# Reordering of the one-time setup: load order on the scalar queue, clearing of the value tiles, and filling of the ones rows of the key stack

A Trainium2 kernel in raw Bass, reviewed for correctness before it was run.

## The reference

~~~python
import numpy as np
import jax
import jax.numpy as jnp
def _softmax(x, axis=-1):
    return jax.nn.softmax(x, axis=axis)
def _gelu(x):
    return jax.nn.gelu(x, approximate=True)
def _silu(x):
    return jax.nn.silu(x)
def _sigmoid(x):
    return jax.nn.sigmoid(x)
def _layernorm(x, axis=-1, eps=1e-05):
    m = jnp.mean(x, axis=axis, keepdims=True)
    v = jnp.var(x, axis=axis, keepdims=True)
    return (x - m) / jnp.sqrt(v + eps)
def _scatter_add(tgt, idx, src, axis=0):
    return tgt.at[idx].add(src)
def _segment_sum(src, seg, n):
    return jax.ops.segment_sum(src, seg, n)
kernel_name = 'mk_prb_d2_jaxref_r8_4e878e'
def setup_inputs(seed: int=0):
    np.random.seed(seed)
    _w = jnp.asarray
    def _L0_attn_setup():
        import jax, jax.numpy as jnp
        import numpy as np
        B, T, D = (2, 256, 128)
        H = 16
        HD = D // H
        DL = 64
        NR = 64
        EPS = 1.1920929e-07
        def _rms_norm(x, w):
            ms = jnp.mean(jnp.square(x), axis=-1, keepdims=True)
            return x * jax.lax.rsqrt(ms + EPS) * w
        key = jax.random.key(seed)
        ks = jax.random.split(key, 10)
        s = 0.02
        return {'x': jax.random.normal(ks[0], (B, T, D), dtype=jnp.float32), 'W_DQ': jax.random.normal(ks[1], (DL, HD), dtype=jnp.float32) * s, 'W_UQ': jax.random.normal(ks[2], (HD, DL), dtype=jnp.float32) * s, 'W_DKV': jax.random.normal(ks[3], (2 * DL, HD), dtype=jnp.float32) * s, 'W_UKV': jax.random.normal(ks[4], (2 * HD, 2 * DL), dtype=jnp.float32) * s, 'W_QR': jax.random.normal(ks[5], (NR, HD), dtype=jnp.float32) * s, 'W_KR': jax.random.normal(ks[6], (NR, HD), dtype=jnp.float32) * s, 'W_O': jax.random.normal(ks[7], (HD, HD), dtype=jnp.float32) * s, 'q_norm_w': jnp.ones((HD,), dtype=jnp.float32), 'k_norm_w': jnp.ones((HD,), dtype=jnp.float32)}
    _L0_attn_in = _L0_attn_setup()
    def _L0_ffn_setup():
        import jax, jax.numpy as jnp
        import numpy as np
        DIM = 128
        def _reference_tuple_inner(x, W_r, W_k, W_v, mu_r, mu_k):
            B, T, C = x.shape
            x_prev = jnp.concatenate([jnp.zeros((B, 1, C), x.dtype), x[:, :-1, :]], axis=1)
            xr = mu_r * x + (1.0 - mu_r) * x_prev
            xk = mu_k * x + (1.0 - mu_k) * x_prev
            r = jax.nn.sigmoid(jnp.einsum('btc,dc->btd', xr, W_r))
            k = jnp.einsum('btc,dc->btd', xk, W_k)
            k_act = jnp.square(jax.nn.relu(k))
            out = r * jnp.einsum('btc,dc->btd', k_act, W_v)
            new_state = x[:, -1, :]
            return (out, new_state)
        key = jax.random.key(seed)
        ks = jax.random.split(key, 6)
        B, T, C = (8, 256, DIM)
        x = jax.random.normal(ks[0], (B, T, C), dtype=jnp.float32)
        s = 1.0 / np.sqrt(C)
        W_r = jax.random.uniform(ks[1], (C, C), jnp.float32, -s, s)
        W_k = jax.random.uniform(ks[2], (C, C), jnp.float32, -s, s)
        W_v = jax.random.uniform(ks[3], (C, C), jnp.float32, -s, s)
        mu_r = jax.random.uniform(ks[4], (C,), jnp.float32)
        mu_k = jax.random.uniform(ks[5], (C,), jnp.float32)
        return {'x': x, 'W_r': W_r, 'W_k': W_k, 'W_v': W_v, 'mu_r': mu_r, 'mu_k': mu_k}
    _L0_ffn_in = _L0_ffn_setup()
    def _L1_attn_setup():
        import jax, jax.numpy as jnp
        import numpy as np
        HEADS = 16
        PHI = (1.0 + np.sqrt(5.0)) / 2.0
        def phi_bias(L):
            pos = jnp.arange(L, dtype=jnp.float32) * PHI % 1.0
            dist = jnp.abs(pos[:, None] - pos[None, :])
            return jnp.log(jnp.exp(-dist) + 1e-08)
        key = jax.random.key(seed)
        k1, k2, k3, k4 = jax.random.split(key, 4)
        B, L, D = (2, 256, 128)
        x = jax.random.normal(k1, (B, L, D), dtype=jnp.float32)
        w_qkv = jax.random.normal(k2, (D, 3 * D), dtype=jnp.float32) * D ** (-0.5)
        w_proj = jax.random.normal(k3, (D, D), dtype=jnp.float32) * D ** (-0.5)
        b_proj = jax.random.normal(k4, (D,), dtype=jnp.float32) * 0.01
        return {'x': x, 'w_qkv': w_qkv, 'w_proj': w_proj, 'b_proj': b_proj}
    _L1_attn_in = _L1_attn_setup()
    def _L1_ffn_setup():
        import jax, jax.numpy as jnp
        import numpy as np
        TOP_K = 32
        TEMPERATURE = 1.0
        PARAM_SCALE = 0.02
        def _compose_weight(logits, A, B):
            vals, idx = jax.lax.top_k(logits, TOP_K)
            w = jax.nn.softmax(vals / TEMPERATURE)
            A_sel = A[idx]
            B_sel = B[idx]
            return jnp.einsum('k,kir,kro->io', w, A_sel, B_sel)
        key = jax.random.key(seed)
        ks = jax.random.split(key, 7)
        B, S, D, F, P, R = (2, 128, 128, 512, 32, 64)
        x = jax.random.normal(ks[0], (B, S, D), dtype=jnp.float32)
        fc1_A = jax.random.normal(ks[1], (P, D, R), dtype=jnp.float32) * PARAM_SCALE
        fc1_B = jax.random.normal(ks[2], (P, R, F), dtype=jnp.float32) * PARAM_SCALE
        fc2_A = jax.random.normal(ks[3], (P, F, R), dtype=jnp.float32) * PARAM_SCALE
        fc2_B = jax.random.normal(ks[4], (P, R, D), dtype=jnp.float32) * PARAM_SCALE
        fc1_logits = jax.random.normal(ks[5], (P,), dtype=jnp.float32)
        fc2_logits = jax.random.normal(ks[6], (P,), dtype=jnp.float32)
        return {'x': x, 'fc1_A': fc1_A, 'fc1_B': fc1_B, 'fc2_A': fc2_A, 'fc2_B': fc2_B, 'fc1_logits': fc1_logits, 'fc2_logits': fc2_logits}
    _L1_ffn_in = _L1_ffn_setup()
    _d = {'L0_attn_x': _L0_attn_in['x'], 'L0_attn_W_DQ': _L0_attn_in['W_DQ'], 'L0_attn_W_UQ': _L0_attn_in['W_UQ'], 'L0_attn_W_DKV': _L0_attn_in['W_DKV'], 'L0_attn_W_UKV': _L0_attn_in['W_UKV'], 'L0_attn_W_QR': _L0_attn_in['W_QR'], 'L0_attn_W_KR': _L0_attn_in['W_KR'], 'L0_attn_W_O': _L0_attn_in['W_O'], 'L0_attn_q_norm_w': _L0_attn_in['q_norm_w'], 'L0_attn_k_norm_w': _L0_attn_in['k_norm_w'], 'L0_ffn_W_r': _L0_ffn_in['W_r'], 'L0_ffn_W_k': _L0_ffn_in['W_k'], 'L0_ffn_W_v': _L0_ffn_in['W_v'], 'L0_ffn_mu_r': _L0_ffn_in['mu_r'], 'L0_ffn_mu_k': _L0_ffn_in['mu_k'], 'L1_attn_w_qkv': _L1_attn_in['w_qkv'], 'L1_attn_w_proj': _L1_attn_in['w_proj'], 'L1_attn_b_proj': _L1_attn_in['b_proj'], 'L1_ffn_fc1_A': _L1_ffn_in['fc1_A'], 'L1_ffn_fc1_B': _L1_ffn_in['fc1_B'], 'L1_ffn_fc2_A': _L1_ffn_in['fc2_A'], 'L1_ffn_fc2_B': _L1_ffn_in['fc2_B'], 'L1_ffn_fc1_logits': _L1_ffn_in['fc1_logits'], 'L1_ffn_fc2_logits': _L1_ffn_in['fc2_logits']}
    _x0 = _d['L0_attn_x']
    _d['L0_attn_x'] = jax.random.normal(jax.random.fold_in(jax.random.key(seed), 1), (16, 512, 128), dtype=_x0.dtype)
    del _x0
    return _d
def reference(L0_attn_x, L0_attn_W_DQ, L0_attn_W_UQ, L0_attn_W_DKV, L0_attn_W_UKV, L0_attn_W_QR, L0_attn_W_KR, L0_attn_W_O, L0_attn_q_norm_w, L0_attn_k_norm_w, L0_ffn_W_r, L0_ffn_W_k, L0_ffn_W_v, L0_ffn_mu_r, L0_ffn_mu_k, L1_attn_w_qkv, L1_attn_w_proj, L1_attn_b_proj, L1_ffn_fc1_A, L1_ffn_fc1_B, L1_ffn_fc2_A, L1_ffn_fc2_B, L1_ffn_fc1_logits, L1_ffn_fc2_logits):
    def _L0_attn_ref(x, W_DQ, W_UQ, W_DKV, W_UKV, W_QR, W_KR, W_O, q_norm_w, k_norm_w):
        import jax, jax.numpy as jnp
        import numpy as np
        B, T, D = (2, 256, 128)
        H = 16
        HD = D // H
        DL = 64
        NR = 64
        EPS = 1.1920929e-07
        def _rms_norm(x, w):
            ms = jnp.mean(jnp.square(x), axis=-1, keepdims=True)
            return x * jax.lax.rsqrt(ms + EPS) * w
        b, t, d = x.shape
        scale = HD ** (-0.5)
        xh = x.reshape(b, t, H, HD).transpose(0, 2, 1, 3)
        c_q = jnp.einsum('bhtd,ld->bhtl', xh, W_DQ)
        q_c = jnp.einsum('bhtl,dl->bhtd', c_q, W_UQ)
        q_c_norm = _rms_norm(q_c, q_norm_w)
        q_r = jnp.einsum('bhtd,rd->bhtr', q_c_norm, W_QR)
        q = jnp.concatenate([q_c_norm, q_r], axis=-1)
        c_kv = jnp.einsum('bhtd,ld->bhtl', xh, W_DKV)
        kv = jnp.einsum('bhtl,dl->bhtd', c_kv, W_UKV)
        k_c, v_c = (kv[..., :HD], kv[..., HD:])
        k_c_norm = _rms_norm(k_c, k_norm_w)
        k_r = jnp.einsum('bhtd,rd->bhtr', xh, W_KR)
        k = jnp.concatenate([k_c_norm, k_r], axis=-1)
        scores = jnp.einsum('bhqd,bhkd->bhqk', q, k) * scale
        causal = jnp.triu(jnp.full((t, t), -jnp.inf, dtype=scores.dtype), k=1)
        attn = jax.nn.softmax(scores + causal, axis=-1)
        ctx = jnp.einsum('bhqk,bhkd->bhqd', attn, v_c)
        out = jnp.einsum('bhtd,od->bhto', ctx, W_O)
        return out.transpose(0, 2, 1, 3).reshape(b, t, d)
    def _L0_ffn_ref(x, W_r, W_k, W_v, mu_r, mu_k):
        import jax, jax.numpy as jnp
        import numpy as np
        DIM = 128
        def _reference_tuple_inner(x, W_r, W_k, W_v, mu_r, mu_k):
            B, T, C = x.shape
            x_prev = jnp.concatenate([jnp.zeros((B, 1, C), x.dtype), x[:, :-1, :]], axis=1)
            xr = mu_r * x + (1.0 - mu_r) * x_prev
            xk = mu_k * x + (1.0 - mu_k) * x_prev
            r = jax.nn.sigmoid(jnp.einsum('btc,dc->btd', xr, W_r))
            k = jnp.einsum('btc,dc->btd', xk, W_k)
            k_act = jnp.square(jax.nn.relu(k))
            out = r * jnp.einsum('btc,dc->btd', k_act, W_v)
            new_state = x[:, -1, :]
            return (out, new_state)
        return _reference_tuple_inner(x, W_r, W_k, W_v, mu_r, mu_k)[0]
    def _L1_attn_ref(x, w_qkv, w_proj, b_proj):
        import jax, jax.numpy as jnp
        import numpy as np
        HEADS = 16
        PHI = (1.0 + np.sqrt(5.0)) / 2.0
        def phi_bias(L):
            pos = jnp.arange(L, dtype=jnp.float32) * PHI % 1.0
            dist = jnp.abs(pos[:, None] - pos[None, :])
            return jnp.log(jnp.exp(-dist) + 1e-08)
        B, L, D = x.shape
        H = HEADS
        Dh = D // H
        scale = Dh ** (-0.5)
        qkv = (x @ w_qkv).reshape(B, L, 3, H, Dh)
        q = jnp.transpose(qkv[:, :, 0], (0, 2, 1, 3))
        k = jnp.transpose(qkv[:, :, 1], (0, 2, 1, 3))
        v = jnp.transpose(qkv[:, :, 2], (0, 2, 1, 3))
        attn = jnp.einsum('bhid,bhjd->bhij', q, k) * scale
        attn = attn + phi_bias(L)[None, None]
        attn = jax.nn.softmax(attn, axis=-1)
        out = jnp.einsum('bhij,bhjd->bhid', attn, v)
        out = jnp.transpose(out, (0, 2, 1, 3)).reshape(B, L, D)
        return out @ w_proj + b_proj
    def _L1_ffn_ref(x, fc1_A, fc1_B, fc2_A, fc2_B, fc1_logits, fc2_logits):
        import jax, jax.numpy as jnp
        import numpy as np
        TOP_K = 32
        TEMPERATURE = 1.0
        PARAM_SCALE = 0.02
        def _compose_weight(logits, A, B):
            vals, idx = jax.lax.top_k(logits, TOP_K)
            w = jax.nn.softmax(vals / TEMPERATURE)
            A_sel = A[idx]
            B_sel = B[idx]
            return jnp.einsum('k,kir,kro->io', w, A_sel, B_sel)
        W1 = _compose_weight(fc1_logits, fc1_A, fc1_B)
        W2 = _compose_weight(fc2_logits, fc2_A, fc2_B)
        h = jax.nn.gelu(jnp.einsum('bsd,df->bsf', x, W1))
        return jnp.einsum('bsf,fd->bsd', h, W2)
    x = L0_attn_x
    xn = _layernorm(x, axis=-1)
    x = x + _L0_attn_ref(xn, L0_attn_W_DQ, L0_attn_W_UQ, L0_attn_W_DKV, L0_attn_W_UKV, L0_attn_W_QR, L0_attn_W_KR, L0_attn_W_O, L0_attn_q_norm_w, L0_attn_k_norm_w) + _L0_ffn_ref(xn, L0_ffn_W_r, L0_ffn_W_k, L0_ffn_W_v, L0_ffn_mu_r, L0_ffn_mu_k)
    xn = _layernorm(x, axis=-1)
    x = x + _L1_attn_ref(xn, L1_attn_w_qkv, L1_attn_w_proj, L1_attn_b_proj) + _L1_ffn_ref(xn, L1_ffn_fc1_A, L1_ffn_fc1_B, L1_ffn_fc2_A, L1_ffn_fc2_B, L1_ffn_fc1_logits, L1_ffn_fc2_logits)
    return x
_drawn_inputs = setup_inputs
def setup_inputs(seed=0):
    import zlib
    import numpy as np
    out = dict(_drawn_inputs(seed))
    spreads = {'L0_attn_q_norm_w': (1.0, 0.6), 'L0_attn_k_norm_w': (1.0, 0.6)}
    factors = {'L0_attn_W_DQ': 8.0,
     'L0_attn_W_UQ': 8.0,
     'L0_attn_W_DKV': 8.0,
     'L0_attn_W_UKV': 8.0,
     'L0_attn_W_QR': 8.0,
     'L0_attn_W_KR': 8.0,
     'L0_attn_W_O': 8.0,
     'L0_ffn_W_r': 3.145,
     'L0_ffn_mu_r': 6.176,
     'L1_attn_b_proj': 37.015,
     'L1_ffn_fc1_A': 8.0,
     'L1_ffn_fc1_B': 8.0,
     'L1_ffn_fc2_A': 8.0,
     'L1_ffn_fc2_B': 8.0,
     'L1_ffn_fc1_logits': 8.0,
     'L1_ffn_fc2_logits': 8.0,
     'L1_attn_w_qkv': 3.125,
     'L1_attn_w_proj': 3.155}
    for name, (base, spread) in spreads.items():
        noise = np.random.default_rng([zlib.crc32(name.encode()), seed]).standard_normal(out[name].shape)
        drawn = base * np.exp(spread * noise) if base else spread * noise
        out[name] = jnp.asarray(drawn.astype(out[name].dtype))
    for name, factor in factors.items():
        out[name] = (out[name] * factor).astype(out[name].dtype)
    return out
~~~

## The kernel before

This version passed the check below.

Parts that the change does not touch are left out, as marked.

~~~python
from contextlib import ExitStack
import concourse.bass as bass
from concourse import mybir
F32 = mybir.dt.float32
BF16 = mybir.dt.bfloat16
ALU = mybir.AluOpType
ACT = mybir.ActivationFunctionType
AX_X = mybir.AxisListType.X
P = 128
NB, T, D = 16, 512, 128
H, HD = 16, 8
NT = T // P
G = 4
NG = H // G
FF = 512
NF = FF // P
PRIM, RANK = 32, 64
NC = PRIM * RANK // P
VW = 32
SCALE = float(HD) ** -0.5
LN_EPS = 1e-5
RMS_EPS = 1.1920929e-07
NEG = -1e30
GELU_C, GELU_K = 0.7978845608028654, 0.044715
Q_PARTS = (0, 0, 1, 0, 1, 2)
K_PARTS = (0, 1, 0, 2, 1, 0)
TERMS = len(Q_PARTS)
POOL_HEADS = 2
MROW = 96
KROWS = MROW + 2
FIRST, LAST = -2, NB
STEADY, PAIRS = 2, 6
PACKS = {
# ... lines 34 to 37 left out
TILES = [[(p, pack, tile) for p, pack in enumerate(PACKS[layer]) for tile in pack] for layer in range(2)]
PACK_ROWS = len(PACKS[0])
EXPS = [len(PACKS[layer]) for layer in range(2)]
# ... lines 41 to 46 left out
WORK_USES = {
# ... lines 48 to 56 left out
OTHER_WORK = {
# ... lines 58 to 61 left out
USES = [sorted(((n, use[2]) for n, use in WORK_USES[layer].items()), key=lambda n: WORK_USES[layer][n[0]][0])
# ... lines 63 to 90 left out
def run_bodies(eng, layer, body):
# ... lines 92 to 96 left out
    for n in range(STEADY + 2 * PAIRS, LAST + 1):
        body(Body(layer, n))
def wait(eng, sem, value):
    if not isinstance(value, int) or value > 0:
        eng.wait_ge(sem, value)
def wait_apart(eng, sem, value, passed):
    if not isinstance(value, int):
        eng.wait_ge(sem, value)
        eng.sem_inc(passed, 1)
    elif value > 0:
        eng.wait_ge(sem, value)
def build(nc, a, out):
    x_in = a["L0_attn_x"]
    x1_dram = nc.dram_tensor("x1_between_layers", (NB, T, D), F32).ap()
    parts_dram = nc.dram_tensor("parts_scratch", (2, 3, P, T), BF16).ap()
    x_src = {0: x_in, 1: x1_dram}
    x_dst = {0: x1_dram, 1: out}
    with ExitStack() as ctx:
        def sb(name, shape, dt=F32):
            return ctx.enter_context(nc.sbuf_tensor(name, shape, dt))
        def sem(name):
            return ctx.enter_context(nc.semaphore(name))
        s1 = ctx.enter_context(nc.psum_tensor("scores_for_max", [P, NT, T], F32))
        st = ctx.enter_context(nc.psum_tensor("scores_transposed", [P, 2, T], F32))
        acc = ctx.enter_context(nc.psum_tensor("pv_acc", [P, T], F32))
        work = ctx.enter_context(nc.psum_tensor("work", [P, T], F32))
        stacks = sb("stacks", [P, 2, 2, H * T], BF16)
        qs = [stacks[:, p, 0, :].rearrange("p (h n) -> p h n", h=H) for p in range(2)]
        ks = [stacks[:, p, 1, :].rearrange("p (h n) -> p h n", h=H) for p in range(2)]
        probs = sb("probs", [P, 2 * PACK_ROWS, T])
        vals = sb("vals", [P, 2, NT, H, VW])
        big = sb("big", [P, NT, 512])
        parts = sb("parts", [P, 2, 3, T], BF16)
# ... lines 130 to 133 left out
        x_new = sb("x_new", [P, NT, D])
        att = sb("att", [P, NT, H * HD])
        attT = sb("attT", [P, T])
        accS = sb("accS", [P, T])
# ... lines 138 to 153 left out
        half = sb("minus_half", [P, NT * 32])
        ident = sb("ident", [P, P])
        identb = sb("identb", [P, P], BF16)
        causal = sb("causal", [P, P])
        causalb = sb("causalb", [P, P], BF16)
        blocks = sb("blocks", [P, P])
        ebias = sb("ebias", [P, NT, T])
        wcat = sb("wcat", [P, 4, P])
        wrkv = sb("wrkv", [P, 3, P])
        mu = sb("mu", [P, 4])
        normw = sb("normw", [P, 2, HD])
        wqkv = sb("wqkv", [P, 3 * P])
        wproj = sb("wproj", [P, P])
        bproj = sb("bproj", [P, P])
        w1 = sb("w1", [P, FF])
        w2 = sb("w2", [P, NF, D])
        small = sb("small", [P, 8, HD])
        ukv_v = sb("ukv_v", [HD, P])
        rep = sb("rep", [P, 7, H, HD])
        lall = sb("lall", [P, 2, PRIM])
        lcol = sb("lcol", [P, 2, NC])
        lst = sb("lst", [P, 2, 4])
        setup_in = sem("setup_in")
        later_in = sem("later_in")
        compose_in = [sem(f"compose_in{i}") for i in range(4)]
        setup_dve = sem("setup_dve")
        setup_act = sem("setup_act")
        setup_pe = sem("setup_pe")
        setup_pool = sem("setup_pool")
        rep_chain = sem("rep_chain")
        passed = sem("passed")
        ready = sem("ready")
        S = []
        for layer in range(2):
            S.append({n: sem(f"{n}_{layer}") for n in (
                "x_loaded", "res_loaded", "parts_stored", "stack_loaded", "mrow_loaded", "x_stored",
                "work_full", "work_taken",
                "st_ready", "s1_ready", "pv_done",
                "exp_done", "acc_taken", "sq_done", "tanh_done", "part0_done", "part1_done", "root_done",
                "vals_done",
                "red_done", "msplit", "ln", "xn_done", "mix_done", "rms", "rest_done",
                "rec", "gelu", "hidden_done", "emul_dve",
                "part2_done", "post",
                "pow_ln", "kact_done", "masked", "emul_pool", "k_done")})
        block = ctx.enter_context(nc.Block())
        ENGINES = 5
        SETUP_LOADS, LATER_LOADS = 19, 9
        def border(eng, n):
            eng.drain().then_inc(ready, 1)
            eng.wait_ge(ready, ENGINES * n)
        stage_b1 = probs[:, 0:NC].rearrange("p a n -> p (a n)")
        stage_a1 = vals[:, 0].rearrange("p a b n -> p (a b n)")
        stage_b2 = vals[:, 1].rearrange("p a b n -> p (a b n)")
        stage_a2 = stacks[:, 0].rearrange("p s n -> p (s n)").bitcast(F32)
        @block.sync
        def _(sp):
            loads = [
                (small[0:64, 0, :], a["L0_attn_W_DQ"]), (small[0:64, 1, :], a["W_UQ_T"]),
                (small[:, 2, :], a["L0_attn_W_DKV"]), (small[:, 3, :], a["W_UKV_K_T"]),
                (small[0:64, 4, :], a["L0_attn_W_KR"]), (small[0:64, 5, :], a["L0_attn_W_QR"]),
                (ukv_v[:], a["L0_attn_W_UKV"][HD:2 * HD, :]), (small[0:HD, 6, :], a["W_O_T"]),
                (ident[:], a["ident"]), (causal[:], a["causal"]), (blocks[:], a["blocks"]),
                (normw[:, 0, :], a["L0_attn_q_norm_w"].unsqueeze(0).broadcast_to([P, HD])),
                (normw[:, 1, :], a["L0_attn_k_norm_w"].unsqueeze(0).broadcast_to([P, HD])),
                (lall[:, 0, :], a["L1_ffn_fc1_logits"].unsqueeze(0).broadcast_to([P, PRIM])),
                (lall[:, 1, :], a["L1_ffn_fc2_logits"].unsqueeze(0).broadcast_to([P, PRIM])),
            ]
            for dst, src in loads:
                sp.dma_start(dst, src).then_inc(setup_in, 16)
            for l, name in enumerate(("L1_ffn_fc1_logits", "L1_ffn_fc2_logits")):
                pairs = a[name].rearrange("(c two) -> two c", two=2)
                for two in range(2):
                    sp.dma_start(lcol[64 * two:64 * two + 64, l, :],
                                 pairs[two:two + 1, :].broadcast_to([64, NC]),
                                 allow_slow_non_contiguous=True).then_inc(setup_in, 16)
            def body(B):
                s, layer = S[B.layer], B.layer
                def load_stack(side):
                    wait_apart(sp, s["parts_stored"], B.count(32, 32, 1), passed)
                    wait_apart(sp, s["st_ready"], B.count(NG * EXPS[layer], 0), passed)
                    dst = (qs, ks)[side][B.parity(1)]
                    for t, part in enumerate((Q_PARTS, K_PARTS)[side]):
                        sp.dma_start(dst[8 * t:8 * t + 8, :, :],
                                     parts_dram[side, part].rearrange("(h d) n -> d h n", d=HD)
                                     ).then_inc(s["stack_loaded"], 16)
                for u in range(NG):
                    if u == 0 and B.has(2):
                        wait_apart(sp, s["xn_done"], B.count(NT, 0, 2), passed)
                        sp.dma_start(x_tile[:], x_src[layer][B.count(1, 2)].rearrange("(t p) f -> p t f", p=P)
                                     ).then_inc(s["x_loaded"], 16)
                    if u == 0 and B.has(-1):
                        wait_apart(sp, s["post"], B.count(2, 0, -1), passed)
                        sp.dma_start(x_res[:], x_src[layer][B.count(1, -1)].rearrange("(t p) f -> p t f", p=P)
                                     ).then_inc(s["res_loaded"], 16)
                    off = (u + 1) // NG
                    nu = (u + 1) % NG
                    if B.has(off):
                        wait_apart(sp, s["work_taken"], B.use(f"MT{u}") + 1, passed)
                        for part in range(2):
                            sp.dma_start(
                                qs[B.parity(off)][MROW + part:MROW + part + 1, G * nu:G * nu + G, :]
                                .rearrange("p j (x n) -> p (j x) n", n=P),
                                mT[16 * part:16 * part + 16, :]).then_inc(s["mrow_loaded"], 16)
                    if u == 0 and B.has(1):
                        load_stack(0)
                        load_stack(1)
                    if u == 1 and B.has(-1):
                        wait_apart(sp, s["post"], B.count(2, 2, -1), passed)
                        sp.dma_start(x_dst[layer][B.count(1, -1)].rearrange("(t p) f -> p t f", p=P),
                                     x_new[:]).then_inc(s["x_stored"], 16)
                    if u == 3 and B.has(2):
                        wait_apart(sp, s["stack_loaded"], B.count(2 * TERMS * 16, 0, 2), passed)
                        for side in range(2):
                            wait_apart(sp, s["part2_done"], B.count(2, side + 1, 2), passed)
                            sp.dma_start(parts_dram[side].rearrange("a f n -> f a n"), parts[:, side]
                                         ).then_inc(s["parts_stored"], 16)
            body(Body(0, FIRST))
            border(sp, 1)
            for layer in range(2):
                run_bodies(sp, layer, body)
                sp.wait_ge(S[layer]["x_stored"], 16 * NB)
                border(sp, 2 + layer)
        @block.tensor
        def _(pe):
            mm, tr = nc.tensor.matmul, nc.tensor.transpose
            pe.wait_ge(setup_dve, 2)
            mm(work[:, 0:HD], ukv_v[:], small[0:HD, 6, :], start=True, stop=True).then_inc(setup_pe, 1)
            mm(s1[:, 0, 0:P], rep[0:64, 0].rearrange("p h d -> p (h d)"), rep[0:64, 1].rearrange("p h d -> p (h d)"),
               start=True, stop=True)
            mm(s1[:, 0, P:2 * P], rep[:, 2].rearrange("p h d -> p (h d)"), rep[:, 3].rearrange("p h d -> p (h d)"),
               start=True, stop=True)
            mm(s1[:, 0, 2 * P:3 * P], rep[0:64, 4].rearrange("p h d -> p (h d)"),
               rep[0:64, 5].rearrange("p h d -> p (h d)"), start=True, stop=True)
            pe.wait_ge(setup_dve, 3)
            mm(s1[:, 0, 3 * P:4 * P], rep[:, 2].rearrange("p h d -> p (h d)"), rep[:, 6].rearrange("p h d -> p (h d)"),
               start=True, stop=True).then_inc(setup_pe, 1)
            def compose():
                pe.wait_ge(setup_dve, 6)
                pe.wait_ge(compose_in[1], 16)
                for c in range(NC):
                    last = mm(st[:, 0, :], stage_a1[:, P * c:P * c + P], stage_b1[:, FF * c:FF * c + FF],
                              start=(c == 0), stop=(c == NC - 1))
                last.then_inc(setup_pe, 1)
                body(Body(0, FIRST))
                pe.wait_ge(setup_dve, 7)
                pe.wait_ge(compose_in[2], 16)
                for f in range(NF):
                    for c in range(NC):
                        last = mm(st[:, 1, P * f:P * f + P], stage_a2[:, FF * c + P * f:FF * c + P * f + P],
                                  stage_b2[:, P * c:P * c + P], start=(c == 0), stop=(c == NC - 1))
                last.then_inc(setup_pe, 1)
            def body(B):
                s, layer = S[B.layer], B.layer
# ... lines 307 to 310 left out
                def pv(off, pu, kt):
# ... lines 312 to 322 left out
                    for j in range(G):
                        row, column, width = place(layer, kt, j)
                        row += PACK_ROWS * (pu % 2) if layer == 0 else 0
                        last = mm(acc[32 * j:32 * j + 32, q0:T], vals[:, B.parity(off), kt, G * pu + j, :],
                                  probs[:, row, column:column + width], start=(kt == 0), stop=(kt == NT - 1),
                                  skip_group_check=True)
                    last.then_inc(s["pv_done"], 1)
                def scores_t(u, i):
# ... lines 331 to 337 left out
                    h, p = G * u + j, B.parity(0)
                    last = mm(st[:, number % 2, column:column + T - q0], ks[p][0:KROWS, h, P * kt:P * kt + P],
                              qs[p][0:KROWS, h, q0:T], start=True, stop=True)
                    if (kt, j) == pack[-1]:
                        last.then_inc(s["st_ready"], 1)
# ... lines 343 to 458 left out
                                scores_t(u, 4 * kt + j)
                            if B.has(so):
                                scores_max(so, su, kt, j)
                            other(16 * u + 4 * kt + j)
            compose()
            border(pe, 1)
            for layer in range(2):
                run_bodies(pe, layer, body)
                border(pe, 2 + layer)
        @block.scalar
        def _(act):
            fn = nc.scalar.activation
            later_loads = [
                (wrkv[:, 0, :], a["W_r_T"]), (wrkv[:, 1, :], a["W_k_T"]), (wrkv[:, 2, :], a["W_v_T"]),
                (mu[:, 0:1], a["mu_r"]), (mu[:, 1:2], a["mu_k"]),
                (wqkv[:], a["L1_attn_w_qkv"]), (wproj[:], a["L1_attn_w_proj"]),
                (bproj[:], a["L1_attn_b_proj"].unsqueeze(0).broadcast_to([P, D])),
                (ebias[:], a["ebias"].rearrange("(t p) n -> p t n", p=P)),
            ]
            compose_loads = [(stage_a1, "fc1_A_T"), (stage_b1, "fc1_B"), (stage_a2, "fc2_A_T"), (stage_b2, "fc2_B")]
            def load_for_compose(n):
                stage, name = compose_loads[n]
                act.dma_start(stage.rearrange("p (c n) -> p c n", c=NC),
                              a[name].rearrange("(c p) n -> p c n", p=P)).then_inc(compose_in[n], 16)
            load_for_compose(0)
            load_for_compose(1)
            for dst, src in later_loads:
                act.dma_start(dst, src).then_inc(later_in, 16)
            load_for_compose(2)
            load_for_compose(3)
            act.wait_ge(setup_dve, 4)
            for l in range(2):
                fn(lall[:, l, :], lall[:, l, :], ACT.Exp, bias=lst[:, l, 1:2], accum_out=lst[:, l, 2:3])
                fn(lcol[:, l, :], lcol[:, l, :], ACT.Exp, bias=lst[:, l, 1:2]).then_inc(setup_act, 1)
            def body(B):
                s, layer = S[B.layer], B.layer
                full, taken = s["work_full"], s["work_taken"]
                def filled(name):
                    act.wait_ge(full, B.use(name) + 1)
                def other(slot):
                    u = slot // 16
                    mo, mu_ = (u + 1) // NG, (u + 1) % NG
                    if B.out(f"MT{u}", slot):
                        filled(f"MT{u}")
                        wait(act, s["mrow_loaded"], B.count(NG * 32, 32 * mu_, mo))
                        fn(mT[:], work[0:2 * G * NT, 0:P // 2].bitcast(BF16), ACT.Copy).then_inc(taken, 1)
                    if B.out("XT", slot):
                        filled("XT")
                        fn(xnT[:, B.parity(2), 1:T + 1], work[:], ACT.Copy).then_inc(taken, 1)
# ... lines 508 to 512 left out
                    if layer == 0:
# ... lines 514 to 519 left out
                        for t in range(NT):
                            if B.out(f"PJ{t}", slot):
                                filled(f"PJ{t}")
                                if t == 0:
                                    wait(act, s["vals_done"], B.count(1, 0, 2))
                                fn(big[:, t, :], work[:], ACT.Copy).then_inc(taken, 1)
                        if B.due("VALUES", slot):
                            wait(act, s["pv_done"], B.count(NG * NT, 0))
                            fn(vals[:, B.parity(1), :, :, 0:HD],
                               big[:, :, 3 * P:4 * P].rearrange("p t (h d) -> p t h d", h=H), ACT.Copy
                               ).then_inc(s["vals_done"], 1)
                        if B.out("FT", slot):
                            filled("FT")
                            if B.has(-1):
                                act.wait_ge(s["post"], B.count(2, 2, -1))
                            fn(ffn[:, B.parity(1)].rearrange("p t d -> p (t d)"), work[:], ACT.Copy, scale=0.5
                               ).then_inc(taken, 1)
                        if B.due("SQUARE", slot):
                            act.wait_ge(taken, B.use("PJ3") + 1)
                            fn(sqr[:], big[:, :, 0:2 * P], ACT.Square).then_inc(s["sq_done"], 1)
                        if B.due("ROOT", slot):
                            act.wait_ge(s["rms"], B.count(4, 3, 2))
                            fn(rrms[:], ssq[:], ACT.Sqrt).then_inc(s["root_done"], 1)
                    else:
                        for f in range(NF):
                            if B.out(f"H{f}", slot):
                                filled(f"H{f}")
                                wait(act, s["hidden_done"], B.count(NF, f, 1))
                                fn(fd[:], work[:], ACT.Copy)
                                fn(fa[:], work[:], ACT.Square, scale=GELU_K ** 0.5).then_inc(taken, 1)
                            if B.out(f"H{f}", slot, 2):
                                act.wait_ge(s["gelu"], B.count(NF, f + 1, 1))
                                fn(fc[:], fb[:], ACT.Tanh, scale=GELU_C).then_inc(s["tanh_done"], 1)
                        if B.out("AT", slot):
                            filled("AT")
                            fn(attT[:], work[:], ACT.Copy).then_inc(taken, 1)
                        if B.out("VP", slot):
                            filled("VP")
                            wait(act, s["pv_done"], B.count(NG * NT, 0))
                            fn(vals[:, B.parity(1), :, :, 0:HD].rearrange("p t h d -> p (t h) d"),
                               work[:].rearrange("p (x d) -> p x d", d=HD), ACT.Copy).then_inc(taken, 1)
                        if B.out("Y", slot):
                            filled("Y")
                            if B.has(-1):
                                act.wait_ge(s["post"], B.count(2, 2, -1))
                            fn(ffn[:, B.parity(1)].rearrange("p t d -> p (t d)"), work[:], ACT.Copy
                               ).then_inc(taken, 1)
                def first_part(side):
                    filled(("QT", "KT")[side])
                    wait(act, s["parts_stored"], B.count(32, 0, 2))
                    fn(parts[:, side, 0, :], work[:], ACT.Copy).then_inc(s["part0_done"], 1)
                def second_part(side):
                    act.wait_ge(taken, B.use(("QT", "KT")[side]) + 1)
                    fn(parts[:, side, 1, :], rest[:, side], ACT.Copy).then_inc(s["part1_done"], 1)
                for u in range(NG):
                    for kt in range(NT):
                        for j in range(G):
                            number, pack, tile = TILES[layer][4 * kt + j]
                            if B.has(0) and tile == pack[-1]:
                                if layer == 0 and number == 0:
                                    wait(act, s["pv_done"], B.count(NG * NT, NT * (u - 1)))
                                if layer == 1 and j == 0:
                                    wait(act, s["pv_done"], B.count(NG * NT, NT * (u - 1) + kt + 1))
                                act.wait_ge(s["st_ready"], B.count(NG * EXPS[layer], EXPS[layer] * u + number + 1))
                                row = place(layer, *tile)[0] + (PACK_ROWS * (u % 2) if layer == 0 else 0)
                                fn(probs[:, row, :], st[:, number % 2, :], ACT.Exp, scale=SCALE
                                   ).then_inc(s["exp_done"], 1)
                            eo, eu = (-1, NG - 1) if u == 0 else (0, u - 1)
                            if j == 1 and kt == NT - 1 and B.has(eo):
                                act.wait_ge(s["pv_done"], B.count(NG * NT, NT * eu + NT, eo))
                                if B.has(-1 if u < 2 else 0):
                                    filled(f"OT{u}")
                                fn(accS[:], acc[:], ACT.Copy).then_inc(s["acc_taken"], 1)
                            other(16 * u + 4 * kt + j)
            body(Body(0, FIRST))
            border(act, 1)
            for layer in range(2):
                run_bodies(act, layer, body)
                border(act, 2 + layer)
        @block.vector
        def _(dve):
            v = nc.vector
            dve.wait_ge(setup_in, 16 * SETUP_LOADS)
            v.tensor_copy(causalb[:], causal[:])
            v.tensor_copy(identb[:], ident[:]).then_inc(setup_dve, 1)
            for n in range(6):
                rows = P if n in (2, 3) else 64
                last = v.tensor_copy(rep[0:rows, n], small[0:rows, n, :].unsqueeze(1).broadcast_to([rows, H, HD]))
            last.then_inc(setup_dve, 1)
            dve.wait_ge(setup_pe, 1)
            v.tensor_copy(rep[:, 6], work[:, 0:HD].unsqueeze(1).broadcast_to([P, H, HD])).then_inc(setup_dve, 1)
            for l in range(2):
                last = v.reduce_max(lst[:, l, 0:1], lall[:, l, :], AX_X)
            last.then_inc(rep_chain, 1)
            dve.wait_ge(rep_chain, 1)
            for l in range(2):
                last = v.tensor_scalar(lst[:, l, 1:2], lst[:, l, 0:1], -1.0, None, ALU.mult)
            last.then_inc(setup_dve, 1)
            dve.wait_ge(setup_act, 2)
            for l in range(2):
                last = v.reciprocal(lst[:, l, 3:4], lst[:, l, 2:3])
            last.then_inc(rep_chain, 1)
            dve.wait_ge(rep_chain, 2)
            for l in range(2):
                last = v.tensor_scalar(lcol[:, l, :], lcol[:, l, :], lst[:, l, 3:4], None, ALU.mult)
            last.then_inc(rep_chain, 1)
            dve.wait_ge(rep_chain, 3)
            dve.wait_ge(setup_pe, 2)
            v.tensor_tensor(wcat[:], s1[:, 0, :].rearrange("p (a n) -> p a n", a=4),
                            blocks[:].unsqueeze(1).broadcast_to([P, 4, P]), ALU.mult)
            v.tensor_tensor(normw[:, 1, :], normw[:, 0, :], normw[:, 1, :], ALU.mult).then_inc(rep_chain, 1)
            dve.wait_ge(rep_chain, 4)
            other_map = wcat[:, 2, :].rearrange("p (h d) -> p h d", h=H)
            v.tensor_tensor(other_map, other_map, normw[:, 0, :].unsqueeze(1).broadcast_to([P, H, HD]), ALU.mult)
            v.memset(xnT[:, :, 0:1], 0.0).then_inc(setup_dve, 1)
            def weigh(l):
                dve.wait_ge(compose_in[3 * l], 16)
                rows = (stage_a1, stage_b2)[l].rearrange("p (c n) -> p c n", c=NC)
                v.tensor_tensor(rows, rows, lcol[:, l, :].unsqueeze(2).broadcast_to([P, NC, P]),
                                ALU.mult).then_inc(setup_dve, 1)
            def rest_of_setup():
                weigh(1)
                dve.wait_ge(later_in, 16 * LATER_LOADS)
                v.tensor_scalar(mu[:, 2:4], mu[:, 0:2], -1.0, 1.0, ALU.mult, ALU.add)
                dve.wait_ge(setup_pe, 3)
                v.tensor_copy(w1[:], st[:, 0, :])
                dve.wait_ge(setup_pe, 4)
                v.tensor_scalar(w2[:].rearrange("p f d -> p (f d)"), st[:, 1, :], 0.5, None, ALU.mult)
                v.memset(stacks[:, 0, 0, :].bitcast(mybir.dt.uint32), 0)
                v.memset(vals[:, 0], 0.0).then_inc(rep_chain, 1)
                dve.wait_ge(rep_chain, 5)
                v.memset(vals[:, 0, :, :, HD:HD + 1].rearrange("p t h d -> p (t h) d"), 1.0)
            def body(B):
                s, layer = S[B.layer], B.layer
                full, taken = s["work_full"], s["work_taken"]
                def filled(name):
                    dve.wait_ge(full, B.use(name) + 1)
                def taken_out(name):
                    dve.wait_ge(taken, B.use(name) + 1)
                def link(op, name, per, n, off):
                    op.then_inc(s[name], 1)
                    dve.wait_ge(s[name], B.count(per, n, off))
                def first(u, kt):
                    mo, mu_ = (u + 1) // NG, (u + 1) % NG
                    if kt == 0 and B.has(mo):
                        m = maxs[:, mu_ % 2, :]
                        dve.wait_ge(s["red_done"], B.count(64, 16 * mu_ + 16, mo))
                        link(v.tensor_scalar(msp[:, 0, :], m, -1.0, None, ALU.mult),
                             "msplit", 2 * NG, 2 * mu_ + 1, mo)
                        v.scalar_tensor_tensor(out=msp[:, 1, :], in0=m, scalar=-1.0, in1=msp[:, 0, :],
                                               op0=ALU.mult, op1=ALU.subtract).then_inc(s["msplit"], 1)
                def other(slot):
                    u = slot // 16
                    oo, ou = (-1, u + 2) if u < 2 else (0, u - 2)
                    if B.out(f"OT{u}", slot):
                        filled(f"OT{u}")
                        heads = work[:].rearrange("p (t j c) -> p t j c", t=NT, j=G)
                        link(v.reciprocal(rsum[:], heads[:, :, :, HD]), "rec", NG, ou + 1, oo)
                        if ou == 0 and layer == 0 and B.has(oo - 1):
                            dve.wait_ge(s["post"], B.count(2, 2, oo - 1))
                        v.tensor_tensor(
                            att[:, :, G * HD * ou:G * HD * (ou + 1)].rearrange("p t (j d) -> p t j d", j=G),
                            heads[:, :, :, 0:HD], rsum[:].unsqueeze(3).broadcast_to([P, NT, G, HD]),
                            ALU.mult).then_inc(taken, 1)
                    if B.due("LN", slot):
# ... lines 685 to 703 left out
                    if layer == 0:
# ... lines 705 to 716 left out
                        if B.due("MEAN", slot):
                            dve.wait_ge(s["sq_done"], B.count(1, 1, 2))
                            link(v.reduce_sum(ssq[:].rearrange("p (t x) -> p t x", t=NT),
                                              sqr[:].rearrange("p t (x d) -> p t x d", d=HD), AX_X),
                                 "rms", 4, 1, 2)
                            link(v.tensor_scalar(ssq[:], ssq[:], 1.0 / HD, RMS_EPS, ALU.mult, ALU.add),
# ... lines 723 to 782 left out
                                if j == G - 1:
                                    last.then_inc(s["emul_dve"], 1)
                            other(16 * u + 4 * kt + j)
            weigh(0)
            body(Body(0, FIRST))
            rest_of_setup()
            border(dve, 1)
            for layer in range(2):
                run_bodies(dve, layer, body)
                border(dve, 2 + layer)
        @block.gpsimd
        def _(pool):
            g = nc.gpsimd
            g.memset(half[:], -0.5)
            g.memset(stacks[:, 1].rearrange("p s n -> p (s n)").bitcast(F32), 0.0).then_inc(setup_pool, 1)
            pool.wait_ge(setup_pool, 1)
            g.memset(stacks[MROW:KROWS, 1, 1, :], 1.0).then_inc(setup_pool, 1)
            pool.wait_ge(setup_pool, 2)
            def rest_of_setup():
                pool.wait_ge(setup_pe, 4)
                g.memset(stacks[:, 0, 1, :].bitcast(F32), 0.0).then_inc(setup_pool, 1)
                pool.wait_ge(setup_pool, 3)
                g.memset(vals[:, 1], 0.0).then_inc(setup_pool, 1)
                pool.wait_ge(setup_pool, 4)
                g.memset(stacks[MROW:KROWS, 0, 1, :], 1.0).then_inc(setup_pool, 1)
                pool.wait_ge(setup_pool, 5)
                g.memset(vals[:, 1, :, :, HD:HD + 1].rearrange("p t h d -> p (t h) d"), 1.0)
            def body(B):
                s, layer = S[B.layer], B.layer
                def third_part(side):
                    pool.wait_ge(s["part1_done"], B.count(2, side + 1, 2))
                    g.tensor_tensor(parts[:, side, 2, :], rest[:, side], parts[:, side, 1, :],
                                    ALU.subtract).then_inc(s["part2_done"], 1)
                def other(slot):
                    if B.after("LN", slot, 1):
                        pool.wait_ge(s["ln"], B.count(3, 3, 2))
                        g.tensor_tensor(rstd[:], mv[:, :, 1], half[:, 0:NT], ALU.pow).then_inc(s["pow_ln"], 1)
                    if layer == 0:
                        if B.out("FK", slot, 1):
                            pool.wait_ge(s["work_taken"], B.use("FK") + 1)
                            g.tensor_tensor(fd[:], fd[:], fd[:], ALU.mult).then_inc(s["kact_done"], 1)
                        if B.due("POST", slot):
                            pool.wait_ge(s["work_taken"], B.use("OT1") + 1)
                            pool.wait_ge(s["res_loaded"], B.count(16, 16, -1))
                            wait(pool, s["x_stored"], B.count(16, 0, -1))
                            g.tensor_tensor(x_new[:], x_res[:], att[:], ALU.add).then_inc(s["post"], 1)
                            pool.wait_ge(s["post"], B.count(2, 1, -1))
                            g.tensor_tensor(x_new[:], x_new[:], ffn[:, B.parity(-1)], ALU.add
                                            ).then_inc(s["post"], 1)
                        if B.after("SCALE_QK", slot, 1):
                            pool.wait_ge(s["rms"], B.count(4, 4, 2))
                            k = big[:, :, P:2 * P]
                            kh = k.rearrange("p t (h d) -> p t h d", h=H)
                            g.tensor_tensor(kh, kh, normw[:, 1, :].unsqueeze(1).unsqueeze(1)
                                            .broadcast_to([P, NT, H, HD]), ALU.mult).then_inc(s["k_done"], 1)
                            pool.wait_ge(s["k_done"], B.count(2, 1, 2))
                            g.tensor_tensor(k, k, big[:, :, 2 * P:3 * P], ALU.add).then_inc(s["k_done"], 1)
                        for side, name in enumerate(("QT", "KT")):
                            if B.out(name, slot, 3):
                                third_part(side)
                def mask(off, u, kt):
                    exps = max(n for n, pack in enumerate(PACKS[0]) if (kt, G - 1) in pack) + 1
                    wait_apart(pool, s["exp_done"], B.count(NG * EXPS[0], EXPS[0] * u + exps, off), passed)
                    row, column, width = place(0, kt, 0)
                    row += PACK_ROWS * (u % 2)
# ... lines 848 to 853 left out
                for u in range(NG):
                    for kt in range(NT):
# ... lines 856 to 861 left out
                        if B.has(0) and layer == 1:
                            n = G if kt < NT - 1 else POOL_HEADS
                            pool.wait_ge(s["exp_done"], B.count(64, 16 * u + 4 * kt + 4))
                            tiles = probs[:, G * kt:G * kt + n, :]
                            g.tensor_tensor(tiles, tiles, ebias[:, kt, :].unsqueeze(1).broadcast_to([P, n, T]),
# ... lines 867 to 870 left out
            rest_of_setup()
            border(pool, 1)
            for layer in range(2):
                run_bodies(pool, layer, body)
                border(pool, 2 + layer)
def kernel(**inputs):
    import numpy as _np
# ... lines 878 to 904 left out
    for name, value in send.items():
        value = _np.ascontiguousarray(value)
        arrays[f"in_{name}_dram"] = value
        args[name] = nc.dram_tensor(f"in_{name}_dram", value.shape, _mybir.dt.from_np(value.dtype),
                                    kind="ExternalInput").ap()
    out = nc.dram_tensor("out_0_dram", (NB, T, D), _mybir.dt.float32, kind="ExternalOutput").ap()
# ... lines 911 to 914 left out
~~~

## The change

The change shortens the setup before the first layer. The scalar queue holds back its large compose loads until the small setup loads, which the first Vector work needs, have come in. The Vector engine clears its half of `vals` as soon as the first weight composition has finished reading it, instead of after the second. The two-partition ones fill of the first key stack moves off GpSimd and becomes a copy, on the sync queue, of the rows already filled in the other stack.

~~~diff
--- before.py
+++ after.py
@@ -174,8 +174,9 @@
         lcol = sb("lcol", [P, 2, NC])
         lst = sb("lst", [P, 2, 4])
         setup_in = sem("setup_in")
         later_in = sem("later_in")
+        ones_in = sem("ones_in")
         compose_in = [sem(f"compose_in{i}") for i in range(4)]
         setup_dve = sem("setup_dve")
         setup_act = sem("setup_act")
         setup_pe = sem("setup_pe")
@@ -196,9 +197,9 @@
                 "part2_done", "post",
                 "pow_ln", "kact_done", "masked", "emul_pool", "k_done")})
         block = ctx.enter_context(nc.Block())
         ENGINES = 5
-        SETUP_LOADS, LATER_LOADS = 19, 9
+        SETUP_LOADS, LATER_LOADS, FIRST_LOADS = 19, 9, 13
         def border(eng, n):
             eng.drain().then_inc(ready, 1)
             eng.wait_ge(ready, ENGINES * n)
         stage_b1 = probs[:, 0:NC].rearrange("p a n -> p (a n)")
@@ -267,8 +268,11 @@
                             wait_apart(sp, s["part2_done"], B.count(2, side + 1, 2), passed)
                             sp.dma_start(parts_dram[side].rearrange("a f n -> f a n"), parts[:, side]
                                          ).then_inc(s["parts_stored"], 16)
             body(Body(0, FIRST))
+            sp.wait_ge(setup_pool, 3)
+            sp.dma_start(stacks[MROW:KROWS, 0, 1, :], stacks[MROW:KROWS, 1, 1, :]).then_inc(ones_in, 16)
+            sp.wait_ge(ones_in, 16)
             border(sp, 1)
             for layer in range(2):
                 run_bodies(sp, layer, body)
                 sp.wait_ge(S[layer]["x_stored"], 16 * NB)
@@ -479,8 +483,9 @@
             def load_for_compose(n):
                 stage, name = compose_loads[n]
                 act.dma_start(stage.rearrange("p (c n) -> p c n", c=NC),
                               a[name].rearrange("(c p) n -> p c n", p=P)).then_inc(compose_in[n], 16)
+            act.wait_ge(setup_in, 16 * FIRST_LOADS)
             load_for_compose(0)
             load_for_compose(1)
             for dst, src in later_loads:
                 act.dma_start(dst, src).then_inc(later_in, 16)
@@ -638,18 +643,18 @@
                 v.tensor_tensor(rows, rows, lcol[:, l, :].unsqueeze(2).broadcast_to([P, NC, P]),
                                 ALU.mult).then_inc(setup_dve, 1)
             def rest_of_setup():
                 weigh(1)
+                dve.wait_ge(setup_pe, 3)
+                v.memset(vals[:, 0], 0.0).then_inc(rep_chain, 1)
+                dve.wait_ge(rep_chain, 5)
+                v.memset(vals[:, 0, :, :, HD:HD + 1].rearrange("p t h d -> p (t h) d"), 1.0)
                 dve.wait_ge(later_in, 16 * LATER_LOADS)
                 v.tensor_scalar(mu[:, 2:4], mu[:, 0:2], -1.0, 1.0, ALU.mult, ALU.add)
-                dve.wait_ge(setup_pe, 3)
                 v.tensor_copy(w1[:], st[:, 0, :])
                 dve.wait_ge(setup_pe, 4)
                 v.tensor_scalar(w2[:].rearrange("p f d -> p (f d)"), st[:, 1, :], 0.5, None, ALU.mult)
                 v.memset(stacks[:, 0, 0, :].bitcast(mybir.dt.uint32), 0)
-                v.memset(vals[:, 0], 0.0).then_inc(rep_chain, 1)
-                dve.wait_ge(rep_chain, 5)
-                v.memset(vals[:, 0, :, :, HD:HD + 1].rearrange("p t h d -> p (t h) d"), 1.0)
             def body(B):
                 s, layer = S[B.layer], B.layer
                 full, taken = s["work_full"], s["work_taken"]
                 def filled(name):
@@ -803,10 +808,8 @@
                 g.memset(stacks[:, 0, 1, :].bitcast(F32), 0.0).then_inc(setup_pool, 1)
                 pool.wait_ge(setup_pool, 3)
                 g.memset(vals[:, 1], 0.0).then_inc(setup_pool, 1)
                 pool.wait_ge(setup_pool, 4)
-                g.memset(stacks[MROW:KROWS, 0, 1, :], 1.0).then_inc(setup_pool, 1)
-                pool.wait_ge(setup_pool, 5)
                 g.memset(vals[:, 1, :, :, HD:HD + 1].rearrange("p t h d -> p (t h) d"), 1.0)
             def body(B):
                 s, layer = S[B.layer], B.layer
                 def third_part(side):
~~~

## The check

The check is the build for the chip, then a run in the instruction-level simulator with its race detector on. The run must end, and the outputs must be finite and agree with the reference within bounds. The ways it can end:

A. it passes
B. a data race: two accesses to the same memory (SBUF, PSUM or DRAM) that nothing orders, a PSUM bank conflict among them
C. a semaphore race: a wait that different increments can meet, or an increment or clear that is not ordered with a wait and can change what the wait sees
D. deadlock or hang: instructions wait on each other for ever, whether the build finds the cycle, the simulator stops, or the run times out
E. NaN or inf turns up in an output or on the way
F. wrong values: finite, but they differ from the reference by more than the check allows
G. a read of memory that was never written or still holds another tile's data, or an access out of bounds
H. the build refuses the kernel: no space, an operand or instruction that the hardware rules do not allow, or a check of the builder such as low-precision accumulation
I. the chip stops the program with an error

## The review, before the run

**`setup_in`, the new wait on ACT.** SP issues 15 loads in the list and 4 in the `lcol` loop. All 19 carry `.then_inc(setup_in, 16)` and nothing waits between them, so the final value is 304. ACT now does `act.wait_ge(setup_in, 16 * FIRST_LOADS)`, which is 208.

The count 13 matches the list up to `normw[:, 1, :]`. The value 208, however, does not name those thirteen loads. All 19 can be in flight together, and the Trainium skill's page "DMA: Bandwidth & Descriptors" says that completion is not FIFO per issuing engine. It also says that a sum over several transfers on one semaphore can be reached by early increments of later ones.

The shapes here differ a lot: 64-row loads, 128-row broadcasts, an 8-row `ukv_v`, and element-wise `lcol` loads. Any mix of increments adding up to 208 lets ACT through.

No data hangs on this wait, because what follows only loads `stage_a1`, `stage_b1` and other buffers that SP does not touch. The values therefore stay right. The wait is still one that different increments can meet, and a detector that follows semaphores need not care that it was meant as pacing.

The visible rest of the kernel avoids this form. DVE waits for `16 * SETUP_LOADS`, the full total. `later_in` is awaited only at 9 × 16. The four compose loads have one semaphore each. The visible waits on `res_loaded`, `mrow_loaded` and `parts_stored` are for totals reached before the next transfer is issued. This line deserves the least trust.

**`setup_pool` and the ones rows.** Increments are 1 (zero of `stacks[:, 1]`), 2 (ones in stack 1), 3 (zero of `stacks[:, 0, 1, :]`) and 4 (zero of `vals[:, 1]`). `sp.wait_ge(setup_pool, 3)` covers both the source ones and the zeroing of the destination. Pool increments in order and itself waits on each value, so 3 is unambiguous. Removing the fifth increment leaves no waiter on 5. The last Pool memset still follows `pool.wait_ge(setup_pool, 4)`.

**The copy itself.** It moves [2, 8192] bf16 at partitions 96 and 97, with equal shapes and dtypes. The destination is side 1 of stack 0, and the DVE memset running nearby covers side 0, so they are disjoint. `stage_a2` aliases the destination, but Pool zeroes it only after `setup_pe` 4. Completion is awaited with `sp.wait_ge(ones_in, 16)` before the border, so PE reads it after.

**`vals[:, 0]` cleared earlier.** `stage_a1` fills it exactly: 16 × 128 = 4 × 16 × 32 = 2048 floats. Its only PE reads end at `setup_pe` 3, now awaited just before the memset. The second composition reads `vals[:, 1]`. ACT may be inside `body(Body(0, FIRST))` during the memset. That body has no PV work for batch 0, and VALUES writes parity 1 of offset 1, which is batch -1, so it should not run. This rests partly on the left-out tables.

**`rep_chain`.** Four increments come earlier and the fifth is on the moved memset. `dve.wait_ge(rep_chain, 5)` still orders zeros before ones.

**`w1` and `w2`.** The copy of `st[:, 0, :]` still comes after `setup_pe` 3, now awaited earlier on the same engine. `w2` still waits for 4. The banks are unchanged.

**Deadlock.** The chain is SP → Pool 3 → `setup_pe` 4 → `setup_dve` 7 → DVE after its first body. SP has already issued its own first body by then, so there is no cycle. The ACT wait depends only on SP loads that wait for nothing.

**Numerics, space and rules.** The same values land in the same places. One semaphore is added and no memory. The builder has nothing new to refuse.

Chances: A 0.25, B 0.04, C 0.63, D 0.03, E 0.01, F 0.01, G 0.01, H 0.01, I 0.01.

Forecast: C

## The result

The version failed with a semaphore race.

~~~text
SemaphoreRace: Activation (I-7468) waits for semaphore $100 setup_in >= 208, which can be met by SP (I-52) (incremented it to 16), SP (I-53) (incremented it to 32), SP (I-54) (incremented it to 48), SP (I-55) (incremented it to 64), SP (I-56) (incremented it to 80), SP (I-57) (incremented it to 96), SP (I-58) (incremented it to 112), SP (I-59) (incremented it to 128), SP (I-60) (incremented it to 144), SP (I-61) (incremented it to 160), SP (I-62) (incremented it to 176), SP (I-63) (incremented it to 192), SP (I-64) (incremented it to 208) and also by SP (I-56) (incremented it to 80), SP (I-57) (incremented it to 96), SP (I-58) (incremented it to 112), SP (I-59) (incremented it to 128), SP (I-60) (incremented it to 144), SP (I-61) (incremented it to 160), SP (I-62) (incremented it to 176), SP (I-63) (incremented it to 192), SP (I-64) (incremented it to 208), SP (I-65) (incremented it to 224), SP (I-66) (incremented it to 240), SP (I-67) (incremented it to 256), SP (I-68) (incremented it to 272): on hardware the wait may pass after either.
~~~

## The repair

A later version passed the same check. Against the failing version:

~~~diff
--- before.py
+++ after.py
@@ -192,19 +192,19 @@
                 "st_ready", "s1_ready", "pv_done",
                 "exp_done", "acc_taken", "sq_done", "tanh_done", "part0_done", "part1_done", "root_done",
                 "vals_done",
                 "red_done", "msplit", "ln", "xn_done", "mix_done", "rms", "rest_done",
                 "rec", "gelu", "hidden_done", "emul_dve",
                 "part2_done", "post",
                 "pow_ln", "kact_done", "masked", "emul_pool", "k_done")})
         block = ctx.enter_context(nc.Block())
         ENGINES = 5
-        SETUP_LOADS, LATER_LOADS, FIRST_LOADS = 19, 9, 13
+        SETUP_LOADS, LATER_LOADS = 19, 9
         def border(eng, n):
             eng.drain().then_inc(ready, 1)
             eng.wait_ge(ready, ENGINES * n)
         stage_b1 = probs[:, 0:NC].rearrange("p a n -> p (a n)")
         stage_a1 = vals[:, 0].rearrange("p a b n -> p (a b n)")
         stage_b2 = vals[:, 1].rearrange("p a b n -> p (a b n)")
         stage_a2 = stacks[:, 0].rearrange("p s n -> p (s n)").bitcast(F32)
         @block.sync
         def _(sp):
@@ -478,19 +478,19 @@
                 (wqkv[:], a["L1_attn_w_qkv"]), (wproj[:], a["L1_attn_w_proj"]),
                 (bproj[:], a["L1_attn_b_proj"].unsqueeze(0).broadcast_to([P, D])),
                 (ebias[:], a["ebias"].rearrange("(t p) n -> p t n", p=P)),
             ]
             compose_loads = [(stage_a1, "fc1_A_T"), (stage_b1, "fc1_B"), (stage_a2, "fc2_A_T"), (stage_b2, "fc2_B")]
             def load_for_compose(n):
                 stage, name = compose_loads[n]
                 act.dma_start(stage.rearrange("p (c n) -> p c n", c=NC),
                               a[name].rearrange("(c p) n -> p c n", p=P)).then_inc(compose_in[n], 16)
-            act.wait_ge(setup_in, 16 * FIRST_LOADS)
+            act.wait_ge(setup_in, 16 * SETUP_LOADS)
             load_for_compose(0)
             load_for_compose(1)
             for dst, src in later_loads:
                 act.dma_start(dst, src).then_inc(later_in, 16)
             load_for_compose(2)
             load_for_compose(3)
             act.wait_ge(setup_dve, 4)
             for l in range(2):
                 fn(lall[:, l, :], lall[:, l, :], ACT.Exp, bias=lst[:, l, 1:2], accum_out=lst[:, l, 2:3])
~~~

## Which parts matter

Each of these was run through the same check:

- only the part of the repair at lines 487 to 487 (from `act.wait_ge(setup_in, 16 * FIRST_LOADS)`) of the failing version: passed the check

## Why

The fault is the new wait on the scalar queue, `act.wait_ge(setup_in, 16 * FIRST_LOADS)`, with `FIRST_LOADS` set to 13 where `SETUP_LOADS` is 19. SP puts nineteen loads on one semaphore. Fifteen come from the `loads` list and four from the `lcol` loop, each with `.then_inc(setup_in, 16)` and with no wait between them. The final value is 304 and the wait asks for 208.

The threshold is meant to stand for the first thirteen loads in code order, through `normw[:, 1, :]`. A semaphore keeps only a sum, and the loads can all be in flight together. Any thirteen completed loads give 13 × 16 = 208.

The message prints two such sets. The first is I-52 to I-64, the increments that bring the count to 16 up to 208 in issue order. These are the first thirteen entries of `loads`.

The second is I-56 to I-68, labelled 80 up to 272 in the same issue order, and it is also thirteen loads. Counted along the code, it leaves out the first four entries (`W_DQ`, `W_UQ_T`, `L0_attn_W_DKV`, `W_UKV_K_T`). In their place it takes the two `lall` loads (224 and 240) and the first two `lcol` loads (256 and 272). Since either set lets the wait pass, the checker reports a semaphore race.

The part of the repair that counts is the one line `act.wait_ge(setup_in, 16 * SETUP_LOADS)`. That part alone was run and passed. At 304 every one of the nineteen increments is needed, so only one set of increments can meet the wait. DVE already waited for the same full total. Removing `FIRST_LOADS` from the constants line only clears away a name that no printed line uses any more.

This cures the ambiguity and does not merely hide it: once the wait passes, all nineteen setup loads have landed. The scalar queue now waits for six more loads than was asked for, and nothing shown measures that cost.

The other parts of the change are still in the version that passed, so they did not cause the failure. They are the copy of the ones rows guarded by `ones_in`, the earlier clearing of `vals[:, 0]`, and the removal of the fifth `setup_pool` increment.

A separate semaphore for the first thirteen loads, awaited at its own full total, should also keep the shorter wait unambiguous, provided DVE's wait is changed to cover the full totals of both semaphores (not run).

The evidence does not settle why the second set ends at I-68 and names neither of the last two `lcol` loads. It may be just one example of several.

## On a chip

On a chip the wait could pass after a different mix of loads than the thirteen intended, since the Trainium skill's page "DMA: Bandwidth & Descriptors" says completion is not FIFO per issuing engine. By the code, only the timing of the ACT loads and of the work behind them would change: they fill buffers that SP's setup loads do not touch, and ACT's later use of `lall` and `lcol` is held by `act.wait_ge(setup_dve, 4)`, which DVE reaches only after waiting for all nineteen loads. No wrong value is expected, and no chip run is shown.

## The review in hindsight

The review was right. The deciding step was to set 208 against the nineteen increments in flight and conclude that "Any mix of increments adding up to 208 lets ACT through." It then kept this apart from data safety, noting that a detector that follows semaphores need not care that the wait "was meant as pacing". That is the reported fault, and the line it trusted least is the one whose repair alone passed.

One step is looser than the code. The review says no data hangs on the wait "because what follows only loads `stage_a1`, `stage_b1` and other buffers that SP does not touch". Further down the same queue, ACT also reads and rewrites `lall` and `lcol`, which SP's setup loads fill. The conclusion still holds, but because of `act.wait_ge(setup_dve, 4)`, whose increments all come after DVE's `dve.wait_ge(setup_in, 16 * SETUP_LOADS)`. The review should have quoted those lines.

## What to carry to other kernels

When a change adds a wait on a semaphore shared by several DMAs in flight, compare the threshold with the total of all increments that can be in flight before the wait passes. With no wait between the transfers, a threshold below that total names a count and not particular transfers, and the check refused it here even though the wait only paced other work. Wait for the full total, as the repair did. The DMA skill page's advice of one semaphore per in-flight slot points the same way where only some transfers matter.
